# A change to a kernel

A Trainium2 kernel in raw Bass. Each change is traced through the code before it is run; then its result is given, and at the end why.

## The inputs

The reference program's inputs, by name, type and shape:

~~~text
x: float32 [1250, 512]
src: int32 [21250]
dst: int32 [21250]
edge_attr_64: float32 [21250, 64]
L0_gnn_W1: float32 [1088, 512]
L0_gnn_b1: float32 [512]
L0_gnn_W2: float32 [512, 512]
L0_gnn_b2: float32 [512]
L0_gnn_W3: float32 [1024, 512]
L0_gnn_b3: float32 [512]
L0_gnn_W4: float32 [512, 512]
L0_gnn_b4: float32 [512]
L0_gnn_gamma: float32 [512]
L0_gnn_beta: float32 [512]
L1_gnn_W_l: float32 [512, 512]
L1_gnn_b_l: float32 [512]
L1_gnn_W_r: float32 [512, 512]
L1_gnn_gamma: float32 [512]
L1_gnn_beta: float32 [512]
L2_gnn_W1: float32 [512, 512]
L2_gnn_b1: float32 [512]
L2_gnn_W2: float32 [512, 512]
L2_gnn_b2: float32 [512]
L3_gnn_W1: float32 [512, 512]
L3_gnn_b1: float32 [512]
L3_gnn_W2: float32 [512, 512]
L3_gnn_b2: float32 [512]
~~~

## The kernel

This version passes the check below. Parts that the changes do not touch are left out, as marked.

~~~python
import concourse.bass as bass
from concourse import mybir
from contextlib import ExitStack
F32 = mybir.dt.float32
F32R = mybir.dt.float32r
F16 = mybir.dt.float16
I32 = mybir.dt.int32
ACT = mybir.ActivationFunctionType
ALU = mybir.AluOpType
AX = mybir.AxisListType
P = 128
N = 1250
D = 512
KD = D // P
E = 21250
ED = 64
R = -(-N // P)
NP = R * P
LASTR = N - (R - 1) * P
TE = 4
BE = TE * P
NB = -(-E // BE)
# ... lines 23 to 27 left out
SRC_CHUNKS = [(0, 427), (427, 427), (854, NP - 854)]
# ... lines 29 to 31 left out
class Blk:
    def __init__(self, k, lead, half, it2=None, total=NB):
        self.k, self.it2, self.total = k, it2, total
        self.lead, self.half = lead, half
    def at(self, off):
        return Blk(self.k + off, self.lead, self.half, self.it2, self.total)
    def real(self):
        return self.it2 is not None or 0 <= self.k < self.total
    def count(self, per, part=None):
        return self.lead * per + (self.k * per + (per if part is None else part))
# ... lines 42 to 44 left out
    def slot(self):
        return self.k % 2
    def number(self):
        return self.k if self.it2 is None else self.it2 + self.k
FIRST_STEP, LOOP_FROM, LOOP_TO, LAST_STEP = -3, 4, NB - 5, NB + 1
assert (LOOP_TO - LOOP_FROM + 1) % 2 == 0
def steps(eng, p, body):
    lead, half = eng.snap(p * NB), eng.snap(p * (NB // 2))
# ... lines 53 to 61 left out
def cols(r, n=D):
    return bass.ds(r * n, n)
def gnn(nc, x, src, dst, eaT, w0a, w0b, w0c, b01, w02, b02, w03, b03, w04, b04, g0, be0,
        w1l, b1l, w1r, g1, be1, w21, b21, w22, b22, w31, b31, w32, b32, out):
    top = ExitStack()
    with top:
        def sb(name, shape, dt=F32, ctx=top):
            return ctx.enter_context(nc.sbuf_tensor(name, shape, dt))
        def pb(name, shape, ctx):
            return ctx.enter_context(nc.psum_tensor(name, shape, F32))
        def sem(name):
            return top.enter_context(nc.semaphore(name))
        def dram(name, shape):
            return nc.dram_tensor(name, shape, F32, kind="Internal").ap()
        p_dram = dram("p_dram", [NP, D])
        q_dram = dram("q_dram", [NP, D])
# ... lines 78 to 84 stand in the diff
        nrdeg = sb("nrdeg", [P, R])
        has = sb("has", [P, R])
        eps_col = sb("eps_col", [P, 1])
        half_pi = sb("half_pi", [P, 1])
        relT = sb("relT", [P, TE, NB])
        srcT = sb("srcT", [P, TE, NB])
        idx_all = sb("idx_all", [P, NB * 2 * TE], I32)
        base_f = sb("base_f", [1, NB])
        base_i = sb("base_i", [1, NB], I32)
# ... lines 94 to 99 stand in the diff
            src_f = sb("src_f", [NB, BE], F32, ctx)
            rel_f = sb("rel_f", [NB, BE], F32, ctx)
            dstc_f = sb("dstc_f", [NB, BE], F32, ctx)
# ... lines 103 to 107 left out
            w_raw = sb("w_raw", [P, 2 * KD, D], F32, ctx)
            w_hi = sb("w_hi", [P, 2 * KD, D], F32R, ctx)
            w_lo = sb("w_lo", [P, 2 * KD, D], F32R, ctx)
            b1_bc = sb("b1_bc", [P, D], F32, ctx)
            zeros = sb("zeros", [P, NP], F32, ctx)
# ... lines 113 to 129 left out
            with nc.Block() as block:
# ... lines 131 to 156 left out
                def _(pool):
# ... lines 158 to 160 left out
                    nc.gpsimd.affine_select(out=ident[:, :], in_=ident[:, :], compare_op=ALU.not_equal, fill=1.0, base=0,
                                            pattern=[[-1, P]], channel_multiplier=1).then_inc(ident_ready, 1)
                @block.vector
                def _(dve_):
# ... lines 165 to 201 left out
                    def bias(cnt, u, reuse):
# ... lines 203 to 220 left out
                def _(act):
# ... lines 222 to 233 left out
                    def high(cnt, u):
                        act.wait_ge(t_ready, cnt)
                        nc.scalar.copy(xT_hi[:, u, :], ps_t[u][:, :]).then_inc(hi_ready, 1)
# ... lines 237 to 261 left out
                def _(pe):
# ... lines 263 to 269 left out
                    def turn(cnt, u):
                        pe.wait_ge(xs_ready, cnt)
                        for k in range(KD):
                            last = nc.tensor.transpose(ps_t[u][:, k * P:(k + 1) * P], xs[:, u, k * P:(k + 1) * P], ident[:, :])
                        last.then_inc(t_ready, 1)
                    def products(cnt, u, reuse):
                        pe.wait_ge(lo_ready, cnt)
                        for j, (ps, ready, evac) in enumerate(((ps_p, p_ready, p_evac), (ps_q, q_ready, q_evac))):
                            if reuse is not None:
                                pe.wait_ge(evac, reuse)
                            for k in range(KD):
                                for i, (a, w) in enumerate(((xT_hi, w_hi), (xT_hi, w_lo), (xT_lo, w_hi))):
                                    last = nc.tensor.matmul(ps[:, :], a[:, u, k * P:(k + 1) * P], w[:, j * KD + k, :],
                                                            start=(k == 0 and i == 0), stop=(k == KD - 1 and i == 2))
                            last.then_inc(ready, 1)
                    turn(1, 0)
                    turn(2, 1)
                    pe.wait_ge(w_split, 2)
                    products(1, 0, None)
                    turn(3, 0)
                    products(2, 1, 1)
                    with pe.Fori(1, R // 2 - 1) as h:
                        turn(h * 2 + 2, 1)
                        products(h * 2 + 1, 0, h * 2)
                        turn(h * 2 + 3, 0)
                        products(h * 2 + 2, 1, h * 2 + 1)
                    turn(R, 1)
                    products(R - 1, 0, R - 2)
# ... lines 298 to 304 stand in the diff
        for layer, (w_x, w_m, vecs) in enumerate(layers, 1):
            if layer > 1:
                with nc.Block() as block:
# ... lines 308 to 311 left out
            mean_layer(nc, sb, pb, sem, sems, layer, ident, eps_col, X, rdeg, nrdeg, has, slow, adjT_dram, w_x, w_m, vecs, out)
def edge_phase(nc, sb, pb, sem, ident, half_pi, relT, srcT, idx_all, base_f, base_i, npass,
               p_dram, q_dram, agg_dram, adj_dram, eaT, w0c, w02, b02):
    with ExitStack() as ctx:
        w_raw = sb("e_w_raw", [P, KD, D], F32, ctx)
# ... lines 317 to 326 stand in the diff
        idx = sb("idx", [P, 2, 2 * TE], I32, ctx)
# ... lines 328 to 350 stand in the diff
        ea_in = [sem(f"edge_ea_in{i}") for i in range(2)]
        p_in = [sem(f"edge_p_in{i}") for i in range(2)]
        q_in = [sem(f"edge_q_in{i}") for i in range(2)]
        def passes(eng, body):
            n = eng.value_load(npass[0:1, 0:1], min_val=1, max_val=MAXPASS)
            with eng.Fori(0, n) as p:
                body(p)
                eng.wait_ge(summed, p * (NB * 32) + NB * 32)
                eng.sem_inc(turn, 1)
        with nc.Block() as block:
            @block.sync
            def _(sp):
# ... lines 363 to 369 stand in the diff
                        if b.at(-2).real():
                            sp.wait_ge(ea_ready, b.at(-2).count(1))
                        for half in range(2):
                            sp.dma_start(ea_raw[half * ED:(half + 1) * ED, b.slot, :],
                                         eaT[:, bass.ds(b.number() * BE, BE)]).then_inc(ea_in[b.slot], 16)
                def one_pass(p):
                    steps(sp, p, step)
                passes(sp, one_pass)
            @block.gpsimd
            def _(pool):
# ... lines 380 to 387 stand in the diff
                def step(s):
                    b = s.at(3)
                    if b.real():
                        if b.at(-2).real():
                            wait(x1_ready, b.at(-2).count(TE))
                        g.tensor_copy(idx[:, b.slot, :], idx_all[:, bass.ds(b.number() * (2 * TE), 2 * TE)]).then_inc(idx_ready, 1)
                        wait(idx_ready, b.count(1))
                        for c in range(TE):
                            g.indirect_dma_start(G[:, b.slot, c * D:(c + 1) * D], None, p_dram,
                                                 bass.IndirectOffsetOnAxis(ap=idx[:, b.slot, c:c + 1], axis=0)).then_inc(p_in[b.slot], 16)
                        wait(p_in[b.slot], b.slot_count(16 * TE))
                        for c in range(TE):
                            g.indirect_dma_start(G[:, b.slot, c * D:(c + 1) * D], None, q_dram,
                                                 bass.IndirectOffsetOnAxis(ap=idx[:, b.slot, TE + c:TE + c + 1], axis=0),
                                                 compute_op=ALU.add).then_inc(q_in[b.slot], 16)
                    b = s.at(-1)
                    if b.real():
                        for half in range(2):
# ... lines 406 to 411 left out
                            g.tensor_tensor(m_lo[:, c], m2[:, c], m_hi[:, c].bitcast(F32), ALU.subtract).then_inc(m_ready, 1)
                    b = s.at(-2)
                    if b.real():
                        if b.at(-1).real():
                            wait(summed, b.at(-1).count(32))
                        wait(adj_evac, b.count(len(SRC_CHUNKS)))
                        wait(agg_evac, b.count(1))
                        row = g.value_load(base_i[0:1, bass.ds(b.number(), 1)], min_val=0, max_val=NP)
                        g.dma_start(adj_dram[bass.ds(row, P), :], adj_sb[:, b.slot, :], accum_op=ALU.add).then_inc(summed, 16)
                        g.dma_start(agg_dram[bass.ds(row, P), :], agg_sb[:, b.slot, :], accum_op=ALU.add).then_inc(summed, 16)
                def one_pass(p):
                    wait(shifted, p + 1)
                    steps(pool, p, step)
                passes(pool, one_pass)
            def passes_dve(dve_, body):
                v = nc.vector
                n = dve_.value_load(npass[0:1, 0:1], min_val=1, max_val=MAXPASS)
                with dve_.Fori(0, n) as p:
                    body(p)
                    dve_.wait_ge(summed, p * (NB * 32) + NB * 32)
                    v.tensor_scalar(relT[:, :, :], relT[:, :, :], float(P), None, ALU.subtract)
                    v.tensor_scalar(base_f[:, :], base_f[:, :], float(P), float(NP), ALU.add, ALU.min).then_inc(dve, 1)
                    dve_.wait_ge(dve, p + 2)
                    v.tensor_copy(base_i[:, :], base_f[:, :]).then_inc(shifted, 1)
# ... lines 436 to 488 stand in the diff
                        if b.at(-2).real():
                            dve_.wait_ge(pre_ready, b.at(-2).count(TE))
                        v.tensor_copy(ea_parts[:, b.slot, :], ea_raw[:, b.slot, :]).then_inc(ea_hi, 1)
                        dve_.wait_ge(ea_hi, b.count(1))
                        v.tensor_tensor(ea_parts[ED:P, b.slot, :], ea_raw[ED:P, b.slot, :],
                                        ea_parts[ED:P, b.slot, :].bitcast(F32), ALU.subtract).then_inc(ea_ready, 1)
                dve_.sem_inc(shifted, 1)
                def one_pass(p):
                    steps(dve_, p, step)
                passes_dve(dve_, one_pass)
# ... lines 499 to 508 stand in the diff
                            act.wait_ge(summed, b.at(-2).count(32))
# ... lines 510 to 620 stand in the diff
                passes(pe, one_pass)
def row_steps(eng, first, last, lo, hi, body):
    for k in range(first, lo):
# ... lines 624 to 626 left out
    for k in range(hi + 1, last + 1):
        body(Blk(k, 0, 0, total=R))
def three_products(nc, ps, a_hi, a_lo, w_hi, w_lo, first, last):
    for k in range(KD):
        for i, (a, w) in enumerate(((a_hi, w_hi), (a_hi, w_lo), (a_lo, w_hi))):
            ins = nc.tensor.matmul(ps[:, :], a[:, k * P:(k + 1) * P], w[:, k, :], start=(first and k == 0 and i == 0),
                                   stop=(last and k == KD - 1 and i == 2))
# ... lines 634 to 640 stand in the diff
        w_hi, w_lo = sb("n0_w_hi", [P, 3 * KD, D], F32R, ctx), sb("n0_w_lo", [P, 3 * KD, D], F32R, ctx)
        b3, b4 = sb("b3", [P, D], F32, ctx), sb("b4", [P, D], F32, ctx)
# ... lines 643 to 646 left out
        adj_in, adjT_sb = sb("adj_in", [P, NP], F32, ctx), sb("adjT_sb", [P, NP], F32, ctx)
# ... lines 648 to 650 left out
        sd, rs = sb("n0_sd", [P, 1], F32, ctx), sb("n0_rs", [P, 1], F32, ctx)
        mdeg, mdeg1, gt = sb("mdeg", [P, 1], F32, ctx), sb("mdeg1", [1, 1], F32, ctx), sb("gt", [1, 1], F32, ctx)
# ... lines 653 to 658 stand in the diff
            sem("n0_" + n) for n in (
                "w_in", "c_in", "w_split", "xs_ready", "T_ready", "hi_ready", "lo_ready", "z_out", "z_ready", "sig", "atan",
                "t_ready", "a_in", "aT_ready", "aT_evac", "aT_out", "d_ready", "dve", "deg_tr", "us_ready", "u_T", "u_hi",
                "u_lo", "y_ready", "y_used", "sd_ready", "turn", "ag_in", "c_dve", "mv_ready")]
# ... lines 663 to 668 stand in the diff
                    sp.dma_start(t[:, :], bcast(b)).then_inc(c_in, 16)
                def step(s):
                    b = s.at(1)
                    if b.real():
                        if b.k > 0 or b.it2 is not None:
                            sp.wait_ge(T_ready, b.at(-1).count(1))
                        sp.dma_start(ag[:, :], agg_dram[bass.ds(b.number() * P, P), :]).then_inc(ag_in, 16)
                        if b.k > 0 or b.it2 is not None:
                            sp.wait_ge(aT_ready, b.at(-1).count(1))
                            sp.wait_ge(d_ready, b.at(-1).count(1))
                        sp.dma_start(adj_in[:, :], adj_dram[bass.ds(b.number() * P, P), :]).then_inc(a_in, 16)
                    if s.real():
                        sp.wait_ge(aT_evac, s.count(1))
                        sp.dma_start(adjT_dram[bass.ds(s.number() * P, P), :], adjT_sb[:, :]).then_inc(aT_out, 16)
                row_steps(sp, -1, R - 1, 0, R - 2, step)
                sp.wait_ge(aT_out, 16 * R)
            @block.scalar
            def _(act):
# ... lines 687 to 692 stand in the diff
                        if b.k > 0 or b.it2 is not None:
                            act.wait_ge(T_ready, b.at(-1).count(1))
                            act.sem_inc(turn, 1)
                        a.copy(xs[:, :], X[:, cols(b.number())]).then_inc(xs_ready, 1)
                    if s.real():
                        act.wait_ge(aT_ready, s.count(1))
                        if s.k > 0 or s.it2 is not None:
                            act.wait_ge(aT_out, s.at(-1).count(16))
                        a.copy(adjT_sb[:, :], ps_adj[:, :]).then_inc(aT_evac, 1)
                row_steps(act, -1, R - 1, 1, R - 2, step)
                act.wait_ge(z_ready, R)
                for h in range(2):
                    c = slice(h * (R // 2) * D, (h + 1) * (R // 2) * D)
                    a.activation(TH[:, c], Z[:, c], ACT.Sigmoid, scale=-1.0).then_inc(sig, 1)
                    act.wait_ge(sig, h + 1)
                    a.activation(TH[:, c], TH[:, c], ACT.Arctan).then_inc(atan, 1)
                for h in range(2):
                    c = slice(h * (R // 2) * D, (h + 1) * (R // 2) * D)
                    act.wait_ge(atan, h + 1)
                    a.activation(TH[:, c], TH[:, c], ACT.Sin, scale=-2.0, bias=half_pi[:, :]).then_inc(t_ready, 1)
                def step2(s):
                    act.wait_ge(u_T, s.count(1))
                    a.copy(T_hi[0][:, :], ps_T[0][:, :]).then_inc(u_hi, 1)
                    for j in range(2):
                        act.wait_ge(mv_ready, s.count(2, j + 1))
                        a.activation(sd[:, :], mv[:, 1:2], ACT.Sqrt, bias=eps_col[:, :]).then_inc(sd_ready, 1)
                row_steps(act, 0, R - 1, 0, R - 1, step2)
# ... lines 720 to 725 stand in the diff
                def z_of(b):
                    dve_.wait_ge(z_out, b.count(1))
                    v.tensor_tensor(Z[:, cols(b.number())], ps_out[:, :], b3[:, :], ALU.add).then_inc(z_ready, 1)
                def step(s):
                    if s.real():
                        dve_.wait_ge(T_ready, s.count(1))
                        for i in range(2):
                            v.tensor_copy(T_hi[i][:, :], ps_T[i][:, :]).then_inc(hi_ready, 1)
                            dve_.wait_ge(hi_ready, s.count(2, i + 1))
                            v.tensor_tensor(T_lo[i][:, :], ps_T[i][:, :], T_hi[i][:, :].bitcast(F32), ALU.subtract).then_inc(lo_ready, 1)
                        dve_.wait_ge(a_in, s.count(16))
                        dve_.sem_inc(turn, 1)
                        v.tensor_reduce(deg[:, bass.ds(s.number(), 1)], adj_in[:, :], AX.X, ALU.add).then_inc(d_ready, 1)
                    if s.k >= 1 or s.it2 is not None:
                        z_of(s.at(-1))
                row_steps(dve_, 0, R, 1, R - 1, step)
                v.wait_ge(d_ready, R)
                v.tensor_reduce(mdeg[:, :], deg[:, :], AX.X, ALU.max).then_inc(deg_tr, 1)
# ... lines 744 to 795 left out
            def _(pe):
                t = nc.tensor
                def step(s):
                    pe.wait_ge(xs_ready, s.count(1))
                    pe.wait_ge(ag_in, s.count(16))
                    for ps, src_ in ((ps_T[0], xs), (ps_T[1], ag)):
                        for k in range(KD):
                            last = t.transpose(ps[:, k * P:(k + 1) * P], src_[:, k * P:(k + 1) * P], ident[:, :])
                    last.then_inc(T_ready, 1)
                    pe.wait_ge(a_in, s.count(16))
                    if s.k > 0 or s.it2 is not None:
                        pe.wait_ge(aT_evac, s.at(-1).count(1))
                    for k in range(R):
                        last = t.transpose(ps_adj[:, k * P:(k + 1) * P], adj_in[:, k * P:(k + 1) * P], ident[:, :])
                    last.then_inc(aT_ready, 1)
                    if s.k > 0 or s.it2 is not None:
                        pe.wait_ge(z_ready, s.at(-1).count(1))
                    pe.wait_ge(lo_ready, s.count(2))
                    three_products(nc, ps_out, T_hi[0], T_lo[0], w_hi[:, 0:KD, :], w_lo[:, 0:KD, :], True, False)
                    three_products(nc, ps_out, T_hi[1], T_lo[1], w_hi[:, KD:2 * KD, :], w_lo[:, KD:2 * KD, :], False, True).then_inc(z_out, 1)
# ... lines 816 to 819 left out
                def step2(s):
                    pe.wait_ge(us_ready, s.count(1))
                    for k in range(KD):
                        last = t.transpose(ps_T[0][:, k * P:(k + 1) * P], us[:, k * P:(k + 1) * P], ident[:, :])
# ... lines 824 to 831 left out
def mean_layer(nc, sb, pb, sem, sems, layer, ident, eps_col, X, rdeg, nrdeg, has, slow, adjT_dram, w_x, w_m, vecs, out):
    n_ = f"n{layer}_"
    with ExitStack() as ctx:
# ... lines 835 to 850 left out
        if layer == 1:
# ... lines 852 to 854 left out
            mean, scale = sb("mean", [P, D], F32, ctx), sb("scale", [P, D], F32, ctx)
# ... lines 856 to 861 left out
        with nc.Block() as block:
            @block.sync
            def _(sp):
# ... lines 865 to 868 left out
                def step(s):
                    if past(s.at(-1)):
                        sp.wait_ge(m_out, s.at(-1).count(1))
                    sp.dma_start(adjT[:, :], adjT_dram[bass.ds(s.number() * P, P), :]).then_inc(a_in, 16)
# ... lines 873 to 881 left out
            def _(act):
# ... lines 883 to 889 left out
                def step(s):
                    if s.real():
                        for i in range(2):
                            if i == 0:
                                act.wait_ge(T_ready, s.count(1))
                            a.copy(T_hi[i][:, :], ps_T[i][:, :]).then_inc(hi_ready, 1)
                    b = s.at(1)
                    if b.real():
                        if past(b.at(-1)):
                            act.wait_ge(T_ready, b.at(-1).count(1))
                            act.sem_inc(turn, 1)
                        a.copy(xs[:, :], X[:, cols(b.number())]).then_inc(xs_ready, 1)
                    if layer != 1 and past(s.at(-1)):
                        deviation(s.at(-1))
# ... lines 904 to 919 left out
            def _(pool):
                if layer == 1:
# ... lines 922 to 924 left out
                    g.affine_select(out=valid[:, :], in_=ones[:, :], compare_op=ALU.is_ge, fill=0.0, base=LASTR - 1,
                                    pattern=[[0, P]], channel_multiplier=-1).then_inc(valid_ready, 1)
            @block.vector
            def _(dve_):
# ... lines 929 to 987 left out
                def step(s):
                    if s.real():
                        low(s)
                    if past(s.at(-1)) and s.at(-1).real():
                        finish(s.at(-1))
                    if s.at(1).real():
                        mean_of(s.at(1))
# ... lines 995 to 1017 left out
            def _(pe):
                t = nc.tensor
                is_slow = pe.value_load(slow[0:1, 0:1], min_val=0, max_val=1)
                def sums(b):
                    pe.wait_ge(a_in, b.count(16))
                    if past(b.at(-1)):
                        pe.wait_ge(ms_ready, b.at(-1).count(1))
                    pe.sem_inc(turn, 1)
                    with pe.If(is_slow):
                        products_of(b, F32)
                    with pe.Else():
                        products_of(b, F32R)
                def products_of(b, dt):
                    for k in range(R):
                        for i, xx in enumerate((X_hi, X_lo)):
                            last = t.matmul(ps_m[:, :], adjT[:, k * P:(k + 1) * P].bitcast(dt), xx[:, cols(k)].bitcast(dt),
                                            start=(k == 0 and i == 0), stop=(k == R - 1 and i == 1))
                    last.then_inc(m_out, 1)
                def turn_both(b):
                    pe.wait_ge(xs_ready, b.count(1))
                    pe.wait_ge(ms_ready, b.count(1))
                    for ps, src_ in ((ps_T[0], xs), (ps_T[1], ms)):
                        for k in range(KD):
                            last = t.transpose(ps[:, k * P:(k + 1) * P], src_[:, k * P:(k + 1) * P], ident[:, :])
# ... lines 1042 to 1048 left out
                def step(s):
                    if s.real():
                        turn_both(s)
                    if s.at(1).real():
                        sums(s.at(1))
                    if s.real():
                        products(s)
# ... lines 1056 to 1098 left out
~~~

## The check

Each version is built for the chip and then run in the instruction-level simulator with its race detector on. The run must end, and the outputs must be finite and agree with the reference within bounds. A version can fail by a data race, a semaphore race, a deadlock, NaN or inf, wrong values, a read of memory that it has not written, or a refusal by the build. The simulator fills memory that was never written with NaN and refuses most reads of bytes that still belong to an earlier tile. The race detector takes semaphore waits and drains, with what follows from them, as order. Queue order serves between TensorE's matmuls and transposes, except in the row-tile case below; on another engine it does not order a compute instruction's write after an earlier compute instruction's read, whatever the distance. It also counts as data races, when nothing orders them, two engines on one PSUM bank and 32-partition quadrant, reads included; two matmuls from different row tiles of one tiling mode into one bank and quadrant; and two Pool instructions in which different Q7 cores both read or both write the same 16 partitions, the cores being counted from each operand's start partition. A wait on an engine's compute instruction covers its earlier compute instructions. Most reads of SBUF or PSUM bytes last written under another tensor's name are refused, padding included.

## Change 1, to the kernel above

~~~diff
--- before.py
+++ after.py
@@ -78,7 +78,6 @@
         agg_dram = dram("agg_dram", [DROWS, D])
         adj_dram = dram("adj_dram", [DROWS, NP])
         adjT_dram = dram("adjT_dram", [R * P, NP])
-        X = sb("X", [P, R * D])
         ident = sb("ident", [P, P])
         deg = sb("deg", [P, R])
         rdeg = sb("rdeg", [P, R])
@@ -94,6 +93,7 @@
         npass = sb("npass", [1, 1], I32)
         slow = sb("slow", [1, 1], I32)
         with ExitStack() as ctx:
+            X = sb("X0", [P, R * D], F32, ctx)
             dst_i = sb("dst_i", [NB, BE], I32, ctx)
             src_i = sb("src_i", [NB, BE], I32, ctx)
             dst_f = sb("dst_f", [NB, BE], F32, ctx)
@@ -298,7 +298,8 @@
                     products(R, 1, R - 1)
         edge_phase(nc, sb, pb, sem, ident, half_pi, relT, srcT, idx_all, base_f, base_i, npass,
                    p_dram, q_dram, agg_dram, adj_dram, eaT, w0c, w02, b02)
-        first_layer(nc, sb, pb, sem, ident, half_pi, eps_col, X, deg, rdeg, nrdeg, has, slow, agg_dram,
+        X = sb("X", [P, R * D])
+        first_layer(nc, sb, pb, sem, ident, half_pi, eps_col, X, x, deg, rdeg, nrdeg, has, slow, agg_dram,
                     adj_dram, adjT_dram, w03, b03, w04, b04, g0, be0)
         sems = [sem("mean_" + n) for n in MEAN_SEMS]
         layers = ((w1r, w1l, [b1l, g1, be1]), (w21, w22, [b21, b22]), (w31, w32, [b31, b32]))
@@ -317,10 +318,7 @@
         w2_hi, w2_lo = sb("w2_hi", [P, KD, D], F32R, ctx), sb("w2_lo", [P, KD, D], F32R, ctx)
         wc_raw = sb("wc_raw", [P, D], F32, ctx)
         wc_hi, wc_lo = sb("wc_hi", [P, D], F32R, ctx), sb("wc_lo", [P, D], F32R, ctx)
-        b2_raw, b2_t = sb("b2_raw", [2, D], F32, ctx), sb("b2_t", [2, D], F32, ctx)
-        b2_hi, b2_parts = sb("b2_hi", [2, D], F32R, ctx), sb("b2_parts", [2, D], F32R, ctx)
-        part, part_sign = sb("part", [2, 1], F32, ctx), sb("part_sign", [2, 1], F32, ctx)
-        ones2 = sb("ones2", [2, P], F32R, ctx)
+        b2 = sb("b2", [P, D], F32, ctx)
         iota_src = sb("iota_src", [P, NP], F16, ctx)
         ea_raw = sb("ea_raw", [P, 2, BE], F32, ctx)
         ea_parts = sb("ea_parts", [P, 2, BE], F32R, ctx)
@@ -328,23 +326,23 @@
         G = sb("G", [P, 2, TE * D], F32, ctx)
         x1 = sb("x1", [P, 2, TE * D], F32, ctx)
         h1 = sb("h1", [P, 2, TE * D], F32, ctx)
-        hT_hi = sb("hT_hi", [P, TE, D], F32R, ctx)
-        hT_lo = sb("hT_lo", [P, TE, D], F32R, ctx)
+        hT_hi = sb("hT_hi", [P, 2, D], F32R, ctx)
+        hT_lo = sb("hT_lo", [P, 2, D], F32R, ctx)
+        x2 = sb("x2", [P, 2, TE * D], F32, ctx)
         m2 = sb("m2", [P, TE * D], F32, ctx)
         m_hi, m_lo = sb("m_hi", [P, TE * D], F32R, ctx), sb("m_lo", [P, TE * D], F32R, ctx)
-        oh_src = sb("oh_src", [P, TE, NP], F16, ctx)
-        oh_win = sb("oh_win", [P, TE, P], F16, ctx)
-        oh_winr = sb("oh_winr", [P, TE, P], F32R, ctx)
+        oh_src = sb("oh_src", [P, 2, TE, NP], F16, ctx)
+        oh_win = sb("oh_win", [P, 2, TE, P], F16, ctx)
+        oh_winr = sb("oh_winr", [P, 2, TE, P], F32R, ctx)
         agg_sb = sb("agg_sb", [P, 2, D], F32, ctx)
         adj_sb = sb("adj_sb", [P, 2, NP], F32, ctx)
-        ps_x2 = pb("ps_x2", [P, TE * D], ctx)
-        ps_pre, ps_tr = pb("ps_pre", [P, D], ctx), pb("ps_tr", [P, D], ctx)
+        ps_pre, ps_tr, ps_x2 = ([pb(f"{n}{i}", [P, D], ctx) for i in range(2)] for n in ("ps_pre", "ps_tr", "ps_x2"))
         ps_adj, ps_agg = pb("ps_adj", [P, D], ctx), pb("ps_agg", [P, D], ctx)
-        (w_in, iota_ready, pool_const, w_split, dve, pre_ready, x1_ready, sig1, atan1, t1_ready, h1_ready, tr_ready,
+        (w_in, iota_ready, x2_evac, w_split, dve, pre_ready, x1_ready, sig1, atan1, t1_ready, h1_ready, tr_ready,
          hi_ready, hT_ready, x2_ready, sig2, atan2, t2_ready, m2_ready, mhi_ready, m_ready, oh_ready, adj_ready,
          adj_evac, agg_ready, agg_evac, summed, ea_hi, ea_ready, idx_ready, shifted, turn) = [
             sem("edge_" + n) for n in (
-                "w_in", "iota_ready", "pool_const", "w_split", "dve", "pre_ready", "x1_ready", "sig1", "atan1", "t1_ready",
+                "w_in", "iota_ready", "x2_evac", "w_split", "dve", "pre_ready", "x1_ready", "sig1", "atan1", "t1_ready",
                 "h1_ready", "tr_ready", "hi_ready", "hT_ready", "x2_ready", "sig2", "atan2", "t2_ready", "m2_ready",
                 "mhi_ready", "m_ready", "oh_ready", "adj_ready", "adj_evac", "agg_ready", "agg_evac", "summed",
                 "ea_hi", "ea_ready", "idx_ready", "shifted", "turn")]
@@ -363,7 +361,7 @@
                 sp.dma_start(w_raw[:, :, :], w02.rearrange("(k p) d -> p k d", p=P)).then_inc(w_in, 16)
                 for half in range(2):
                     sp.dma_start(wc_raw[half * ED:(half + 1) * ED, :], w0c).then_inc(w_in, 16)
-                    sp.dma_start(b2_raw[half:half + 1, :], b02.rearrange("(a d) -> a d", a=1)).then_inc(w_in, 16)
+                sp.dma_start(b2[:, :], bcast(b02)).then_inc(w_in, 16)
                 def step(s):
                     b = s.at(3)
                     if b.real():
@@ -380,8 +378,6 @@
                 g = nc.gpsimd
                 g.iota(iota_src[:, :], pattern=[[1, NP]], base=0, channel_multiplier=0,
                        allow_small_or_imprecise_dtypes=True).then_inc(iota_ready, 1)
-                g.iota(part[:, :], pattern=[[0, 1]], base=0, channel_multiplier=1,
-                       allow_small_or_imprecise_dtypes=True).then_inc(pool_const, 1)
                 def wait(s, v):
                     pool.wait_ge(s, v)
                     pool.sem_inc(turn, 1)
@@ -436,53 +432,48 @@
             @block.vector
             def _(dve_):
                 v = nc.vector
-                v.memset(ones2[:, :].bitcast(F32), 1.0)
-                dve_.wait_ge(w_in, 16 * 5)
-                dve_.wait_ge(w_split, 3)
+                dve_.wait_ge(w_in, 16 * 4)
+                dve_.wait_ge(w_split, 2)
                 v.tensor_tensor(w2_lo[:, :, :], w_raw[:, :, :], w2_hi[:, :, :].bitcast(F32), ALU.subtract)
-                v.tensor_tensor(wc_lo[:, :], wc_raw[:, :], wc_hi[:, :].bitcast(F32), ALU.subtract)
-                dve_.wait_ge(pool_const, 1)
-                v.tensor_scalar(part_sign[:, :], part[:, :], -2.0, 1.0, ALU.mult, ALU.add)
-                v.tensor_scalar(b2_t[:, :], b2_raw[:, :], part[:, 0:1], None, ALU.mult).then_inc(dve, 1)
-                dve_.wait_ge(dve, 1)
-                v.scalar_tensor_tensor(b2_parts[:, :], b2_hi[:, :].bitcast(F32), part_sign[:, 0:1], b2_t[:, :],
-                                       ALU.mult, ALU.add).then_inc(w_split, 1)
+                v.tensor_tensor(wc_lo[:, :], wc_raw[:, :], wc_hi[:, :].bitcast(F32), ALU.subtract).then_inc(w_split, 1)
                 dve_.wait_ge(iota_ready, 1)
-                def one_hots(b):
+                def step(s):
                     for c in range(TE):
-                        i = b.number()
-                        v.tensor_scalar(oh_src[:, c, :], iota_src[:, :], srcT[:, c, bass.ds(i, 1)], None, ALU.is_equal)
-                        v.tensor_scalar(oh_win[:, c, :], iota_src[:, 0:P], relT[:, c, bass.ds(i, 1)], None, ALU.is_equal)
-                        last = v.tensor_scalar(oh_winr[:, c, :], iota_src[:, 0:P], relT[:, c, bass.ds(i, 1)], None, ALU.is_equal)
-                    last.then_inc(oh_ready, 1)
-                def step(s):
-                    for c in range(TE):
+                        b, e = (s, c - 1) if c > 0 else (s.at(-1), TE - 1)
+                        if b.real():
+                            dve_.wait_ge(x2_ready, b.count(TE, e + 1))
+                            v.tensor_tensor(x2[:, b.slot, cols(e)], ps_x2[e % 2][:, :], b2[:, :], ALU.add).then_inc(x2_evac, 1)
                         b = s.at(2)
                         if b.real():
                             if c == 0:
                                 dve_.wait_ge(q_in[b.slot], b.slot_count(16 * TE))
                             dve_.wait_ge(pre_ready, b.count(TE, c + 1))
-                            v.tensor_tensor(x1[:, b.slot, cols(c)], ps_pre[:, :], G[:, b.slot, cols(c)], ALU.add).then_inc(x1_ready, 1)
-                        if s.real():
-                            dve_.wait_ge(tr_ready, s.count(TE, c + 1))
-                            v.tensor_copy(hT_hi[:, c, :], ps_tr[:, :]).then_inc(hi_ready, 1)
-                            dve_.wait_ge(hi_ready, s.count(TE, c + 1))
-                            v.tensor_tensor(hT_lo[:, c, :], ps_tr[:, :], hT_hi[:, c, :].bitcast(F32), ALU.subtract).then_inc(hT_ready, 1)
-                    b = s.at(-1)
-                    if b.real():
-                        for c in range(TE):
-                            if c % 2 == 0:
-                                dve_.wait_ge(t2_ready, b.count(2, c // 2 + 1))
-                            v.tensor_tensor(m2[:, cols(c)], ps_x2[:, cols(c)], m2[:, cols(c)], ALU.mult).then_inc(m2_ready, 1)
-                        if b.at(-1).real():
-                            dve_.wait_ge(agg_ready, b.at(-1).count(1))
-                        one_hots(b)
-                    b = s.at(1)
-                    if b.real():
-                        dve_.wait_ge(t1_ready, b.count(1))
-                        for c in range(TE):
-                            v.tensor_tensor(h1[:, b.slot, cols(c)], x1[:, b.slot, cols(c)], h1[:, b.slot, cols(c)],
-                                            ALU.mult).then_inc(h1_ready, 1)
+                            v.tensor_tensor(x1[:, b.slot, cols(c)], ps_pre[c % 2][:, :], G[:, b.slot, cols(c)], ALU.add).then_inc(x1_ready, 1)
+                        b, e = (s, c + 1) if c < TE - 1 else (s.at(1), 0)
+                        if b.real():
+                            dve_.wait_ge(hi_ready, b.count(TE, e + 1))
+                            v.tensor_tensor(hT_lo[:, e % 2, :], ps_tr[e % 2][:, :], hT_hi[:, e % 2, :].bitcast(F32), ALU.subtract).then_inc(hT_ready, 1)
+                        b = s.at(-1)
+                        if b.real():
+                            if c == 0 and b.at(-2).real():
+                                dve_.wait_ge(adj_ready, b.at(-2).count(len(SRC_CHUNKS)))
+                                dve_.sem_inc(turn, 1)
+                            i = bass.ds(b.number(), 1)
+                            v.tensor_scalar(oh_src[:, b.slot, c, :], iota_src[:, :], srcT[:, c, i], None, ALU.is_equal)
+                            v.tensor_scalar(oh_win[:, b.slot, c, :], iota_src[:, 0:P], relT[:, c, i], None, ALU.is_equal)
+                            v.tensor_scalar(oh_winr[:, b.slot, c, :], iota_src[:, 0:P], relT[:, c, i], None, ALU.is_equal).then_inc(oh_ready, 1)
+                        b = s.at(-1)
+                        if b.real() and c in (1, 2):
+                            dve_.wait_ge(t2_ready, b.count(2, c))
+                            for e in (2 * c - 2, 2 * c - 1):
+                                v.tensor_tensor(m2[:, cols(e)], x2[:, b.slot, cols(e)], m2[:, cols(e)], ALU.mult).then_inc(m2_ready, 1)
+                        b = s.at(1)
+                        if b.real() and c == 2:
+                            for e in range(TE):
+                                if e % 2 == 0:
+                                    dve_.wait_ge(t1_ready, b.count(2, e // 2 + 1))
+                                v.tensor_tensor(h1[:, b.slot, cols(e)], x1[:, b.slot, cols(e)], h1[:, b.slot, cols(e)],
+                                                ALU.mult).then_inc(h1_ready, 1)
                     b = s.at(3)
                     if b.real():
                         dve_.wait_ge(ea_in[b.slot], b.slot_count(32))
@@ -499,10 +490,9 @@
             @block.scalar
             def _(act):
                 a = nc.scalar
-                act.wait_ge(w_in, 16 * 5)
+                act.wait_ge(w_in, 16 * 4)
                 a.copy(w2_hi[:, :, :], w_raw[:, :, :]).then_inc(w_split, 1)
                 a.copy(wc_hi[:, :], wc_raw[:, :]).then_inc(w_split, 1)
-                a.copy(b2_hi[:, :], b2_raw[:, :]).then_inc(w_split, 1)
                 def evac_adj(b, j):
                     if b.real():
                         if j == 0 and b.at(-2).real():
@@ -510,111 +500,122 @@
                         o, n = SRC_CHUNKS[j]
                         act.wait_ge(adj_ready, b.count(len(SRC_CHUNKS), j + 1))
                         a.copy(adj_sb[:, b.slot, o:o + n], ps_adj[:, 0:n]).then_inc(adj_evac, 1)
+                def evac_agg(b):
+                    if b.real():
+                        if b.at(-2).real():
+                            act.wait_ge(summed, b.at(-2).count(32))
+                        act.wait_ge(agg_ready, b.count(1))
+                        a.copy(agg_sb[:, b.slot, :], ps_agg[:, :]).then_inc(agg_evac, 1)
+                def high(b, e):
+                    if b.real():
+                        act.wait_ge(tr_ready, b.count(TE, e + 1))
+                        a.copy(hT_hi[:, e % 2, :], ps_tr[e % 2][:, :]).then_inc(hi_ready, 1)
+                def arctan(b, half, x_, ready, free, t_, sig, atan):
+                    if b.real():
+                        c = slice(half * 2 * D, (half + 1) * 2 * D)
+                        act.wait_ge(ready, b.count(TE, 2 * half + 2))
+                        free(b, half)
+                        a.activation(t_(b)[:, c], x_[:, b.slot, c], ACT.Sigmoid, scale=-1.0).then_inc(sig, 1)
+                        act.wait_ge(sig, b.count(2, half + 1))
+                        a.activation(t_(b)[:, c], t_(b)[:, c], ACT.Arctan).then_inc(atan, 1)
+                def sine(b, half, t_, atan, ready):
+                    if b.real():
+                        c = slice(half * 2 * D, (half + 1) * 2 * D)
+                        act.wait_ge(atan, b.count(2, half + 1))
+                        a.activation(t_(b)[:, c], t_(b)[:, c], ACT.Sin, scale=-2.0, bias=half_pi[:, :]).then_inc(ready, 1)
+                def h1_free(b, half):
+                    if b.at(-2).real():
+                        act.wait_ge(tr_ready, b.at(-2).count(TE))
+                def m2_free(b, half):
+                    if b.at(-1).real():
+                        act.wait_ge(m_ready, b.at(-1).count(2, half + 1))
+                def arctan1(b, half):
+                    arctan(b, half, x1, x1_ready, h1_free, lambda b: h1[:, b.slot, :], sig1, atan1)
                 def arctan2(b, half):
-                    if b.real():
-                        c = slice(half * 2 * D, (half + 1) * 2 * D)
-                        act.wait_ge(x2_ready, b.count(TE, 2 * half + 2))
-                        if b.at(-1).real():
-                            act.wait_ge(m_ready, b.at(-1).count(2, half + 1))
-                        a.activation(m2[:, c], ps_x2[:, c], ACT.Sigmoid, scale=-1.0).then_inc(sig2, 1)
-                        act.wait_ge(sig2, b.count(2, half + 1))
-                        a.activation(m2[:, c], m2[:, c], ACT.Arctan).then_inc(atan2, 1)
-                def step(s):
-                    m = s.at(-2)
-                    evac_adj(m, 0)
+                    arctan(b, half, x2, x2_evac, m2_free, lambda b: m2, sig2, atan2)
+                def sine1(b, half):
+                    sine(b, half, lambda b: h1[:, b.slot, :], atan1, t1_ready)
+                def sine2(b, half):
+                    sine(b, half, lambda b: m2, atan2, t2_ready)
+                def step(s):
                     arctan2(s.at(-1), 1)
-                    evac_adj(m, 1)
-                    b = s.at(-1)
-                    if b.real():
-                        for half in range(2):
-                            c = slice(half * 2 * D, (half + 1) * 2 * D)
-                            act.wait_ge(atan2, b.count(2, half + 1))
-                            a.activation(m2[:, c], m2[:, c], ACT.Sin, scale=-2.0, bias=half_pi[:, :]).then_inc(t2_ready, 1)
-                    evac_adj(m, 2)
-                    if m.real():
-                        act.wait_ge(agg_ready, m.count(1))
-                        a.copy(agg_sb[:, m.slot, :], ps_agg[:, :]).then_inc(agg_evac, 1)
-                    b = s.at(1)
-                    if b.real():
-                        act.wait_ge(atan1, b.count(1))
-                        a.activation(h1[:, b.slot, :], h1[:, b.slot, :], ACT.Sin, scale=-2.0, bias=half_pi[:, :]).then_inc(t1_ready, 1)
-                    b = s.at(2)
-                    if b.real():
-                        act.wait_ge(x1_ready, b.count(TE))
-                        if b.at(-2).real():
-                            act.wait_ge(tr_ready, b.at(-2).count(TE))
-                        a.activation(h1[:, b.slot, :], x1[:, b.slot, :], ACT.Sigmoid, scale=-1.0).then_inc(sig1, 1)
-                        act.wait_ge(sig1, b.count(1))
-                        a.activation(h1[:, b.slot, :], h1[:, b.slot, :], ACT.Arctan).then_inc(atan1, 1)
+                    evac_agg(s.at(-2))
+                    high(s, 1)
+                    sine2(s.at(-1), 0)
+                    sine2(s.at(-1), 1)
+                    evac_adj(s.at(-2), 0)
+                    high(s, 2)
+                    sine1(s.at(1), 0)
+                    sine1(s.at(1), 1)
+                    evac_adj(s.at(-2), 1)
+                    high(s, 3)
+                    arctan1(s.at(2), 0)
                     arctan2(s, 0)
+                    evac_adj(s.at(-2), 2)
+                    high(s.at(1), 0)
+                    arctan1(s.at(2), 1)
                 def one_pass(p):
                     steps(act, p, step)
                 passes(act, one_pass)
             @block.tensor
             def _(pe):
                 t = nc.tensor
-                pe.wait_ge(w_split, 4)
+                pe.wait_ge(w_split, 3)
+                def bank_free(sem, b, c):
+                    if c >= 2:
+                        pe.wait_ge(sem, b.count(TE, c - 1))
+                    elif b.at(-1).real():
+                        pe.wait_ge(sem, b.at(-1).count(TE, c + 3))
                 def rest_of_first(b, c):
                     if c == 0:
                         pe.wait_ge(ea_ready, b.count(1))
-                    if c > 0:
-                        pe.wait_ge(x1_ready, b.count(TE, c))
-                    elif b.at(-1).real():
-                        pe.wait_ge(x1_ready, b.at(-1).count(TE))
+                    bank_free(x1_ready, b, c)
                     for i, w in enumerate((wc_hi, wc_lo)):
-                        last = t.matmul(ps_pre[:, :], ea_parts[:, b.slot, c * P:(c + 1) * P], w[:, :], start=(i == 0), stop=(i == 1))
+                        last = t.matmul(ps_pre[c % 2][:, :], ea_parts[:, b.slot, c * P:(c + 1) * P], w[:, :], start=(i == 0), stop=(i == 1))
                     last.then_inc(pre_ready, 1)
                 def adjacency(b, j):
-                    n_ = len(SRC_CHUNKS)
-                    if j == 0:
-                        pe.wait_ge(oh_ready, b.count(1))
+                    chunks = len(SRC_CHUNKS)
                     if j > 0:
-                        pe.wait_ge(adj_evac, b.count(n_, j))
+                        pe.wait_ge(adj_evac, b.count(chunks, j))
                     elif b.at(-1).real():
-                        pe.wait_ge(adj_evac, b.at(-1).count(n_))
+                        pe.wait_ge(adj_evac, b.at(-1).count(chunks))
                     o, n = SRC_CHUNKS[j]
                     for k in range(TE):
-                        last = t.matmul(ps_adj[:, 0:n], oh_win[:, k, :], oh_src[:, k, o:o + n], start=(k == 0), stop=(k == TE - 1))
+                        last = t.matmul(ps_adj[:, 0:n], oh_win[:, b.slot, k, :], oh_src[:, b.slot, k, o:o + n], start=(k == 0), stop=(k == TE - 1))
                     last.then_inc(adj_ready, 1)
                 def sums(b):
+                    pe.wait_ge(oh_ready, b.count(TE))
                     pe.wait_ge(m_ready, b.count(2))
                     if b.at(-1).real():
                         pe.wait_ge(agg_evac, b.at(-1).count(1))
                     for k in range(TE):
                         for i, m in enumerate((m_hi, m_lo)):
-                            last = t.matmul(ps_agg[:, :], oh_winr[:, k, :], m[:, cols(k)], start=(k == 0 and i == 0),
+                            last = t.matmul(ps_agg[:, :], oh_winr[:, b.slot, k, :], m[:, cols(k)], start=(k == 0 and i == 0),
                                             stop=(k == TE - 1 and i == 1))
                     last.then_inc(agg_ready, 1)
                 def turn_h(b, c):
                     pe.wait_ge(h1_ready, b.count(TE, c + 1))
-                    if c > 0:
-                        pe.wait_ge(hT_ready, b.count(TE, c))
-                    elif b.at(-1).real():
-                        pe.wait_ge(hT_ready, b.at(-1).count(TE))
+                    bank_free(hT_ready, b, c)
                     for k in range(KD):
-                        last = t.transpose(ps_tr[:, k * P:(k + 1) * P], h1[:, b.slot, c * D + k * P:c * D + (k + 1) * P], ident[:, :])
+                        last = t.transpose(ps_tr[c % 2][:, k * P:(k + 1) * P], h1[:, b.slot, c * D + k * P:c * D + (k + 1) * P], ident[:, :])
                     last.then_inc(tr_ready, 1)
                 def second(b, c):
                     pe.wait_ge(hT_ready, b.count(TE, c + 1))
-                    if b.at(-1).real():
-                        pe.wait_ge(m2_ready, b.at(-1).count(TE, c + 1))
-                    for k in range(KD):
-                        for i, (h, w) in enumerate(((hT_hi, w2_hi), (hT_hi, w2_lo), (hT_lo, w2_hi))):
-                            t.matmul(ps_x2[:, cols(c)], h[:, c, k * P:(k + 1) * P], w[:, k, :], start=(k == 0 and i == 0), stop=False)
-                    t.matmul(ps_x2[:, cols(c)], ones2[:, :], b2_parts[:, :], start=False, stop=True).then_inc(x2_ready, 1)
+                    bank_free(x2_evac, b, c)
+                    three_products(nc, ps_x2[c % 2], hT_hi[:, c % 2, :], hT_lo[:, c % 2, :], w2_hi, w2_lo, True, True).then_inc(x2_ready, 1)
                 def step(s):
                     for c in range(TE):
                         if s.at(2).real():
                             rest_of_first(s.at(2), c)
                         if s.at(-2).real():
-                            if c < len(SRC_CHUNKS):
-                                adjacency(s.at(-2), c)
+                            if c == 0:
+                                sums(s.at(-2))
                             else:
-                                sums(s.at(-2))
+                                adjacency(s.at(-2), c - 1)
+                        b = s if c < TE - 1 else s.at(1)
+                        if b.real():
+                            turn_h(b, (c + 1) % TE)
                         if s.real():
-                            turn_h(s, c)
-                    if s.real():
-                        for c in range(TE):
                             second(s, c)
                 def one_pass(p):
                     steps(pe, p, step)
@@ -634,7 +635,7 @@
     return ins
 def bcast(vec):
     return vec.rearrange("(a d) -> a d", a=1).to_broadcast([P, D])
-def first_layer(nc, sb, pb, sem, ident, half_pi, eps_col, X, deg, rdeg, nrdeg, has, slow, agg_dram,
+def first_layer(nc, sb, pb, sem, ident, half_pi, eps_col, X, x, deg, rdeg, nrdeg, has, slow, agg_dram,
                 adj_dram, adjT_dram, w03, b03, w04, b04, g0, be0):
     with ExitStack() as ctx:
         w_raw = sb("n0_w_raw", [P, 3 * KD, D], F32, ctx)
@@ -653,6 +654,7 @@
         ps_T = [pb(f"n0_ps_T{i}", [P, D], ctx) for i in range(2)]
         ps_adj = pb("n0_ps_adj", [P, NP], ctx)
         ps_out, ps_deg = pb("n0_ps_out", [P, D], ctx), pb("n0_ps_deg", [1, P], ctx)
+        x_in = sem("n0_x_in")
         (w_in, c_in, w_split, xs_ready, T_ready, hi_ready, lo_ready, z_out, z_ready, sig, atan, t_ready, a_in, aT_ready,
          aT_evac, aT_out, d_ready, dve, deg_tr, us_ready, u_T, u_hi, u_lo, y_ready, y_used, sd_ready, turn, ag_in,
          c_dve, mv_ready) = [
@@ -663,6 +665,9 @@
         with nc.Block() as block:
             @block.sync
             def _(sp):
+                sp.wait_ge(x_in, 1)
+                sp.dma_start(X[:, 0:(R - 1) * D].rearrange("p (r d) -> p r d", d=D), x[0:(R - 1) * P, :].rearrange("(r p) d -> p r d", p=P)).then_inc(x_in, 16)
+                sp.dma_start(X[0:LASTR, (R - 1) * D:], x[(R - 1) * P:N, :]).then_inc(x_in, 16)
                 sp.dma_start(w_raw[:, 0:2 * KD, :], w03.rearrange("(k p) d -> p k d", p=P)).then_inc(w_in, 16)
                 sp.dma_start(w_raw[:, 2 * KD:, :], w04.rearrange("(k p) d -> p k d", p=P)).then_inc(w_in, 16)
                 for t, b in ((b3, b03), (b4, b04), (gam, g0), (bet, be0)):
@@ -687,6 +692,7 @@
                 a = nc.scalar
                 act.wait_ge(w_in, 32)
                 a.copy(w_hi[:, :, :], w_raw[:, :, :]).then_inc(w_split, 1)
+                act.wait_ge(x_in, 33)
                 def step(s):
                     b = s.at(1)
                     if b.real():
@@ -720,6 +726,7 @@
             @block.vector
             def _(dve_):
                 v = nc.vector
+                v.memset(X[:, (R - 1) * D:], 0.0).then_inc(x_in, 1)
                 dve_.wait_ge(w_split, 1)
                 v.tensor_tensor(w_lo[:, :, :], w_raw[:, :, :], w_hi[:, :, :].bitcast(F32), ALU.subtract).then_inc(w_split, 1)
                 dve_.wait_ge(c_in, 64)
~~~

### Trace

1. The hunks in order:
 - gnn: `X` leaves `top`. `X0` [P, 5120] is made inside the setup scope, and a new `X` is made after `edge_phase`. `first_layer` also gets `x`.
 - edge buffers: `b2_*`, `part*` and `ones2` go and `b2` [P, D] comes. `hT_*` shrink to 2 slots, `x2` is added, and `oh_*` get 2 slots.
 - PSUM: `ps_pre`, `ps_tr` and `ps_x2` have two banks each, plus `ps_adj` and `ps_agg`.
 - semaphores: `pool_const` becomes `x2_evac`.
 - sync/Pool: one `b2` load, and the iota of `part` is gone.
 - Vector: the prologue is cut and the step is interleaved over c.
 - Scalar: `hT_hi` copies are added, the activations go in halves, and `b2_hi` is gone.
 - TensorE: `bank_free` is used, the order of work is new, and the bias matmul is gone.
 - first_layer: semaphore `x_in`, two loads of `x` and a memset.

2. Space. NB = ceil(21250/512) = 42.
 Edge tensors in KiB: weights 8+16+2+4+2, iota 2.5, ea 8, G/x1/h1 48, hT 8, x2 16, m2 8, m_hi/m_lo 16, oh 20+2+4, agg 4, adj 10. That is about 178.5, plus roughly 4 held at top level, under 208.
 PSUM takes 2+2+2+1+1 = 8 banks of [P, 512] fp32, exactly the eight the Trainium skill's PSUM page gives.

3. Is the new `X` fully written under its own name? LASTR = 1250 - 9*128 = 98. `v.memset(X[:, (R - 1) * D:], 0.0).then_inc(x_in, 1)` fills block 9 on all 128 partitions. `sp.wait_ge(x_in, 1)` then releases the two loads, for blocks 0 to 8 and for rows 0 to 97 of block 9. `act.wait_ge(x_in, 33)` equals 1+16+16, the full total, so two DMAs on one semaphore do no harm. Only the memset can meet the wait for 1. Closed for the printed reader `a.copy(xs...)`.

4. Edge prologue. DMAs on `w_in` are w02, two halves of w0c, and b02, so 4*16 = 64, matching both waits. `w_split` gets 2 from Scalar, Vector waits for 2 and adds 1, and TensorE waits for 3. Both `_lo` writes precede that increment on Vector. Counts agree.

5. What left with the removed prologue? The old lines had `v.tensor_scalar(b2_t[:, :], ...).then_inc(dve, 1)` and `dve_.wait_ge(dve, 1)`, so `dve` entered the pass loop at 1. The new prologue has no increment of `dve`. Does anything still count on it? `passes_dve` is unchanged: `v.tensor_scalar(base_f[:, :], ...).then_inc(dve, 1)` and then `dve_.wait_ge(dve, p + 2)`.
 Old: in pass p the value is 1 + (p+1) = p+2, exactly met.
 New: pass 0 gives value 1 against a wait for 2. In pass 1 it would be 2 against 3, but pass 1 is never reached.

6. Could another increment fill the gap? The new Vector step increments `x2_evac`, `x1_ready`, `hT_ready`, `turn`, `oh_ready`, `m2_ready`, `h1_ready`, `ea_hi` and `ea_ready`. Scalar and TensorE, printed in full, never name `dve`. Pool's lines 406 to 411 are left out. They stand in the per-block product split and are untouched, and the old total of exactly p+2 needed none from there. `MAXPASS` and `n` do not matter: `min_val=1`, so the body runs at least once. `dve` starts at 0, since it is a fresh semaphore of `edge_phase`.

7. Does an earlier deadlock come inside a step? Take a middle step s.
 TensorE at c=0: `sums(s-2)` needs `oh_ready` and `m_ready` from step s-1. `turn_h(s, 1)` needs `h1_ready` from step s-1 and `hT_ready(s-1, 3)`, which Vector gave at c=2 of step s-1.
 Scalar `high(s, 1)` follows, then Vector's `hT_lo` for e=1, then `second(s, 1)`. `second(s, 0)` waits for `x2_evac(s-1, 2)`, given at c=3 of step s-1.
 At c=2 Vector waits for `hi_ready(s, 3)`. Scalar reaches it after `sine1` and `evac_adj(s-2, 1)`, whose matmuls TensorE issues before `turn_h(s, 3)`.
 At c=3 Vector needs `high(s+1, 0)`. This sits behind `arctan2(s, 0)`, which needs `x2_evac(s, 1)`, already given at c=2. No cycle.
 First trips: at s = -1 the branch `s.at(1)` turns block 0's first chunk. Last: at step NB, `s.at(-1)` evacuates chunk 3 of block 41. Both ends are covered.

8. Races in the step.
 - `hT_hi[e % 2]` is rewritten after `tr_ready(e)`. `turn_h(e)` is issued behind `second(e-2)`, so that wait covers the matmul reads.
 - `ps_tr[i]` is read by Scalar, then by Vector after `hi_ready`, then rewritten after `hT_ready`.
 - `x2` slot: Vector's own read in the `m2` product of block s-2 and its later write are joined through `m2_ready`, Pool's `m_ready`, `sums(s-2)` and `x2_ready(s, 0)`.
 - `x1` slot: `turn_h(s, c)` waits for `h1_ready(s, c)` and is issued before `rest_of_first(s+2, c)`, whose `pre_ready` gates the write.
 - `oh_*`: two blocks back, `adj_ready` at all three chunks also covers `sums`, which is issued earlier on TensorE.
 - `h1` is rewritten after `tr_ready(b-2)`, and `m2` after `m_ready(b-1)`.
 Nothing open remains among the printed lines.

9. Consequence of step 5. In pass 0 all 42 blocks finish and `summed` reaches 42*32 = 1344. Vector passes that wait, updates `relT` and `base_f`, and sits at `dve >= 2` with `dve` at 1. The next `shifted` increment never comes. Pool in pass 1, if there is one, waits on `shifted >= 2`. With a single pass the other engines leave and the block's end still lacks Vector.

10. Ranking. The lost increment is certain on every schedule and is met at the end of the first edge pass, before the first layer. The other rewrites close on their counts. The forecast is a hang at `dve_.wait_ge(dve, p + 2)`.

Verdict before the run: it deadlocks (chance of passing: 3 in 100).

### Result

The version deadlocked.

~~~text
DeadlockException: Deadlock detected!
simulate(): machine quiescent with 6 timeline(s) still parked — deadlock:
  Core 0: DVE waits for an instruction of its own.
  The program has branches, so an instruction said to be still to come may never run.
  Core 0: DVE is stuck at I-2489 (TensorCopy, kernel.py:431): edge_dve (Sem129) is 1 and must be >= 2. DVE I-2485 (TensorScalarPtr, kernel.py:429) adds 1 on each pass of its loop, and DVE is stuck in that loop at I-2489.
  Core 0: SP is stuck at I-4734 (EventSemaphore, just before kernel.py:669): barrier_Pool_Activation_PE_DVE_SP_release (Sem97) is 0 and must be >= 1. PL I-4737 (EventSemaphore) would add 4, but comes 1 instruction after I-4736, where PL is stuck; 6 more instructions would add to it.
  Core 0: PL is stuck at I-4736 (EventSemaphore): barrier_Pool_Activation_PE_DVE_SP_gather (Sem96) is 3 and must be >= 4. DVE I-4731 (Drain, just before kernel.py:729) would add 1, but comes 4 instructions after I-2489, where DVE is stuck; 24 more instructions would add to it.
  Core 0: ACT is stuck at I-4728 (EventSemaphore, just before kernel.py:694): barrier_Pool_Activation_PE_DVE_SP_release (Sem97) is 0 and must be >= 1. PL I-4737 (EventSemaphore) would add 4, but comes 1 instruction after I-4736, where PL is stuck; 6 more instructions would add to it.
  Core 0: PE is stuck at I-4730 (EventSemaphore, just before kernel.py:810): barrier_Pool_Activation_PE_DVE_SP_release (Sem97) is 0 and must be >= 1. PL I-4737 (EventSemaphore) would add 4, but comes 1 instruction after I-4736, where PL is stuck; 6 more instructions would add to it.
~~~

## Trying a fix

Step 5 found this fault: DVE is stuck at I-2489, the `base_i` copy at line 431, with `edge_dve` at 1 against 2. Only I-2485, at line 429, increments it. The wait has to count p + 1, which needs no replacement for the deleted prologue increment.

~~~diff
--- before.py
+++ after.py
@@ -428,5 +428,5 @@
                     v.tensor_scalar(relT[:, :, :], relT[:, :, :], float(P), None, ALU.subtract)
                     v.tensor_scalar(base_f[:, :], base_f[:, :], float(P), float(NP), ALU.add, ALU.min).then_inc(dve, 1)
-                    dve_.wait_ge(dve, p + 2)
+                    dve_.wait_ge(dve, p + 1)
                     v.tensor_copy(base_i[:, :], base_f[:, :]).then_inc(shifted, 1)
             @block.vector
~~~

In pass p the `base_f` instruction brings `dve` to p + 1, exactly the new wait, which also covers the earlier `relT` write. `shifted` then releases Pool's next pass. The remaining risk is a fault that the hang hid: a later pass, or the first layer, where `x_in` mixes a memset increment with two DMAs. The printed counts and slot reuses close, so a pass is likely. Chance of passing: 88 in 100.

The patched version passed the check.

The pass confirms the cure: the patched wait asks for the one increment that each pass makes. It adds no order and gives up no part of the change. The failing run showed a single pass, so later passes are argued from the count only, and the version was not run on a chip. One place remains: `x_in` is 1 before its first DMA, where the Trainium skill's DMA page asks for a dedicated semaphore at 0.

## Why change 1 failed

The deciding rule is counting in the code: a wait above every increment that can come before it never clears. Before the change the `b2_t` increment in the prologue supplied the extra one that `p + 2` counts. The repaired wait still orders the `base_f` write before its read by the copy. The sequencer on a chip would wait the same way, so a chip would hang too (not run).

The trace in hindsight. The forecast of the trace was right. Steps 5 and 6 decided it: the lost prologue increment, the unchanged wait at p + 2, and `min_val=1`, which forces at least one pass. Step 9 left the number of passes open; the other engines, parked at the barrier after their pass loops, show one pass.

The passing run of the patched version, which shares these lines, bears out the no-cycle and no-race findings of steps 7 and 8 for the simulator. Step 6 reasoned past left-out Pool lines 406 to 411; the value 1 in the message settles that they add nothing.

To carry over. When a prologue is removed, list every semaphore increment in it and recount each later wait on those semaphores, above all in unchanged helper code whose threshold has that increment built in as an offset.
